# A change to a kernel

A Trainium2 kernel in raw Bass. Each change is traced through the code before it is run; then its result is given, and at the end why.

## The inputs

From the reference program:

~~~python
kernel_name = 'mk_vit_tower_d1_tok_img1024_r4_604493'
~~~

The reference program's inputs, by name, type and shape:

~~~text
x: float32 [8, 3, 256, 256]
L0_tok_scharr: float32 [2, 1, 3, 3]
L0_attn_Wq: float32 [256, 256]
L0_attn_bq: float32 [256]
L0_attn_Wk: float32 [256, 256]
L0_attn_bk: float32 [256]
L0_attn_Wv: float32 [256, 256]
L0_attn_bv: float32 [256]
L0_ffn_Wg: float32 [8, 256]
L0_ffn_W1: float32 [8, 1024, 256]
L0_ffn_b1: float32 [8, 1024]
L0_ffn_Wo: float32 [256, 512]
L0_ffn_bo: float32 [256]
~~~

## The kernel

This version passes the check below. Parts that the changes do not touch are left out, as marked.

~~~python
from contextlib import ExitStack
import concourse.bass as bass
from concourse import mybir
F32 = mybir.dt.float32
F32R = mybir.dt.float32r
BF16 = mybir.dt.bfloat16
I32 = mybir.dt.int32
U32 = mybir.dt.uint32
ALU = mybir.AluOpType
ACT = mybir.ActivationFunctionType
AX = mybir.AxisListType
# ... lines 12 to 17 stand in the diff
HEAD = SIZE // 16
EXPERTS, TOP = 8, 2
H = 512
KH = H // P
REGION = IMAGES * SIZE + P
MAX_TILES = (IMAGES * SIZE * TOP + EXPERTS * (P - 1)) // P
LEAST_TILES = IMAGES * SIZE * TOP // P
ROWS = (EXPERTS + 1) * REGION
# ... lines 26 to 32 stand in the diff
def shape_constants():
    import numpy as np
    c = np.zeros((P, C_ALL), np.float32)
    r = np.arange(P)
    c[:, C_ID:C_ID + P] = np.eye(P)
    c[:, C_UP:C_UP + P] = r[:, None] == r[None, :] - 1
    c[:, C_DOWN:C_DOWN + P] = r[:, None] == r[None, :] + 1
    c[:, C_MASK:C_MASK + P] = np.where(r[:, None] // HEAD == r[None, :] // HEAD, 0.0, NEVER)
    c[:, C_BEFORE:C_BEFORE + P] = r[:, None] < r[None, :]
    c[:, C_IOTA:C_IOTA + EXPERTS] = np.arange(EXPERTS)
# ... lines 43 to 55 stand in the diff
    def overlaid(whole, *parts):
        with nc.sbuf_tensor(whole[0], [P, whole[1]], whole[2]) as tensor:
            pass
        tensors = [sb(name, [P, words], dt) for name, words, dt in parts]
        rest = whole[1] - sum(words for _, words, _ in parts)
        sb(f"{whole[0]}_rest", [P, rest])
# ... lines 62 to 76 stand in the diff
    GW = SIZE + 2
    gray_hi = w1_lo[:, LAST:LAST + 2 * GW].rearrange("p (t c) -> p t c", t=2)
    gray_lo = w1_lo[:, LAST + 2 * GW:LAST + 4 * GW].rearrange("p (t c) -> p t c", t=2)
    halo_in = w1_lo[0:9, LAST + 4 * GW:LAST + 4 * GW + 2 * SIZE].rearrange("p (t c) -> p t c", t=2)
    halo_w = w1_hi[0:9, LAST:LAST + 4 * P].rearrange("p (t k o) -> p t k o", t=2, k=2)
    front_w, _, late_1 = overlaid(("front_w", 6 * 2 * P + 2 * 2 * KD * D, F32R), ("below", 2 * KH * D, F32R), ("late_1", 2 * H, F32))
# ... lines 83 to 88 left out
    shared = sb("shared", [P, EXPERTS * 2 * H])
    xs_img = shared[:, 0:3072].rearrange("p (b c t w) -> p b c t w", b=2, c=3, t=2)
    gray = shared[:, 3072:3584].rearrange("p (t w) -> p t w", t=2)
    xn1 = shared[:, 3584:4096].rearrange("p (t w) -> p t w", t=2)
    stage = shared[:, 4096:7168].rearrange("p (b w) -> p b w", b=NS)
# ... lines 94 to 118 stand in the diff
    sumT = [a.rearrange("p (g k t) -> p g k t", g=2, k=KH) for a in (front_w[:, 2 * KH * D:2 * KH * D + 2 * H], xT[:, :])]
    cst = sb("cst", [P, C_UP])
    ident = cst[:, C_ID:C_ID + P]
    before = sb("before", [P, P], BF16)
    ones = sb("ones", [P, P], BF16)
    bv_all = sb("bv_all", [P, D])
    bo_all = sb("bo_all", [P, D])
# ... lines 126 to 131 left out
    mv = sb("mv", [P, 2, 2, 2])
    vare = sb("vare", [P, 2, 2])
    rstd = sb("rstd", [P, 2, 2])
    neg_half = sb("neg_half", [P, 2])
# ... lines 136 to 147 left out
    best_f = sb("best_f", [P, 2, TOP])
    chosen_all = sb("chosen_all", [P, TILES, TOP, EXPERTS], BF16)
# ... lines 150 to 152 left out
    weight = sb("weight", [P, TILES * TOP])
    wsum = sb("wsum", [P, 2])
    place = sb("place", [P, 2, EXPERTS])
# ... lines 156 to 177 stand in the diff
    ps_conv = bank[0:2]
    ps_xT, ps_q, ps_k, ps_v, ps_s, ps_pv = bank[2:8]
    ps_rank, ps_xn2T, ps_gate, ps_pT = ps_q, ps_k, ps_s, ps_pv
# ... lines 181 to 184 left out
    ps_y = bank[0:2]
    S = {n: sem(n) for n in (
        "consts_in taps_in halo_taps_in qkv_in small_in regions_zeroed pads_set bf_set "
        "before_made bands_made bands_split halo_made qkv_hi qkv_split band_hi "
        "gray_first gray_made gray_hi_made gray_split conv_done edge_made h_made "
# ... lines 190 to 198 stand in the diff
    stage_in = [sem(f"stage_in{i}") for i in range(NS)]
    scattered = [sem(f"scattered{i}") for i in range(2)]
# ... lines 201 to 207 stand in the diff
    CHUNKS = EXPERTS * KD
    EARLY = IMAGES
    def live(u):
        return 0 <= u < IMAGES
    def three(k_range):
# ... lines 213 to 221 stand in the diff
    def _(sp):
        def load_image(u):
            if u >= 2:
                sp.wait_ge(S["gray_made"], u - 1)
            sp.dma_start(xs_img[:, u % 2], x[u].rearrange("c (t p) w -> p c t w", p=P)).then_inc(x_in[u % 2], 16)
        sp.dma_start(cst[:, :], consts[:, 0:C_UP]).then_inc(S["consts_in"], 16)
        sp.dma_start(early, consts[:, C_UP:C_ALL]).then_inc(S["consts_in"], 16)
        load_image(0)
        sp.dma_start(stage_qkv[:, 0], wqT.rearrange("(k p) e -> p k e", p=P)).then_inc(S["qkv_in"], 16)
        sp.dma_start(stage_qkv[:, 1], wkT.rearrange("(k p) e -> p k e", p=P)).then_inc(S["qkv_in"], 16)
        sp.dma_start(stage_qkv[:, 2], wvT.rearrange("(k p) e -> p k e", p=P)).then_inc(S["qkv_in"], 16)
# ... lines 233 to 241 stand in the diff
        def load_chunk(c):
            if c == 2:
                sp.wait_ge(S["qkv_split"], 3)
            if c >= NS:
                sp.wait_ge(S["w1_lo_made"], c - NS + 1)
# ... lines 247 to 260 left out
        for s in range(STEPS):
            if live(s - 4):
                u = s - 4
                sp.wait_ge(S["res_made"], 2 * (u + 1))
# ... lines 265 to 274 left out
            if s == IMAGES:
                sp.wait_ge(S["xT_done"], IMAGES)
                sp.wait_ge(S["h_made"], 2 * IMAGES)
                sp.wait_ge(S["w1_lo_made"], EARLY)
# ... lines 279 to 284 left out
        u = IMAGES - 1
        sp.wait_ge(S["res_made"], 2 * (u + 1))
        sp.dma_start(resid[u * SIZE:(u + 1) * SIZE, :].rearrange("(t p) w -> p t w", p=P),
                             h_all[:, u % 4]).then_inc(res_stored[u % 4], 16)
# ... lines 289 to 328 stand in the diff
    def _(act):
        act.dma_start(taps[:, :], scharr.rearrange("k o a b -> (k o a b)").partition_broadcast(P)).then_inc(S["taps_in"], 16)
        for c in range(3):
            with nc.allow_non_contiguous_dma(reason="18 values"):
                act.dma_start(htap[3 * c:3 * c + 3, 0, :], scharr.rearrange("k o a b -> b (k o a)")).then_inc(S["halo_taps_in"], 16)
        def gray_first(u):
# ... lines 335 to 337 left out
            act.activation(gray, xs_img[:, u % 2, 0], ACT.Copy, scale=GRAY[0]).then_inc(S["gray_first"], 1)
        def gray_high(u):
# ... lines 340 to 342 left out
            act.activation(gray_hi[:, :, 1:1 + SIZE], gray, ACT.Copy).then_inc(S["gray_hi_made"], 1)
# ... lines 344 to 350 left out
        def split_high(c, staged, ready, loads):
            act.wait_ge(ready, loads)
            act.activation(w1_hi[:, c * 2 * H:(c + 1) * 2 * H], staged, ACT.Copy).then_inc(S["w1_hi_made"], 1)
        def split_late(c):
            split_high(c, late[(c - EARLY) % 2], late_in[(c - EARLY) % 2], 16 * ((c - EARLY) // 2 + 1))
        gray_first(0)
        act.wait_ge(S["bands_made"], 6)
        act.activation(band[:, 0], band_raw, ACT.Copy).then_inc(S["band_hi"], 1)
        gray_high(0)
        act.dma_start(bv_all[:, :], bv.partition_broadcast(P)).then_inc(S["small_in"], 16)
        act.dma_start(bo_all[:, :], bo.partition_broadcast(P)).then_inc(S["small_in"], 16)
# ... lines 362 to 430 left out
        def e_high(j, p, first=False):
            act.wait_ge(S["e_T"], j + 1)
# ... lines 433 to 436 left out
        def e_sigmoid(j, p, first=False):
            act.wait_ge(S["e_b_made"], j + 1)
            if not first:
                act.wait_ge(S["e_out_made"], j - 1)
            act.activation(e_sig[:, p], e_b[:, p], ACT.Sigmoid).then_inc(S["e_sig_made"], 1)
        e_high(0, 0, True)
        e_high(1, 1, True)
        act.wait_ge(res_stored[3], 16 * IMAGES // 4)
# ... lines 445 to 447 left out
        def two_tiles(i):
            e_high(2 * i + 1, 1)
            e_sigmoid(2 * i, 0)
            e_high(2 * i + 2, 0)
            e_sigmoid(2 * i + 1, 1)
# ... lines 453 to 463 stand in the diff
            if not first:
# ... lines 465 to 485 stand in the diff
        def split_low(c, staged):
            pool.wait_ge(S["w1_hi_made"], c + 1)
            cols = slice(c * 2 * H, (c + 1) * 2 * H)
            pool.tensor_tensor(w1_lo[:, cols], staged, w1_hi[:, cols].bitcast(F32), ALU.subtract)\
                .then_inc(S["w1_lo_made"], 1)
        steps = 0
        def inverse_deviation(norm, u, moments, made):
            nonlocal steps
            pool.wait_ge(S[moments], u + 1)
            pool.tensor_scalar(vare[:, norm], mv[:, norm, :, 1], EPS_LN, None, ALU.add).then_inc(S["pool_step"], 1)
            steps += 1
            pool.wait_ge(S["pool_step"], steps)
            pool.tensor_tensor(rstd[:, norm], vare[:, norm], neg_half[:, :], ALU.pow).then_inc(S[made], 1)
        pool.memset(neg_half[:, :], -0.5).then_inc(S["pool_step"], 1)
        steps += 1
        pool.wait_ge(S["pool_step"], steps)
        def scatter(u):
            pool.wait_ge(S["places_made"], u + 1)
            for t in range(2):
                for k in range(TOP):
                    pool.indirect_dma_start(
                        rows_in, bass.IndirectOffsetOnAxis(ap=place_i[:, 2 * u + t, k:k + 1], axis=0),
                        xn2[:, u % 2, t, :], None).then_inc(scattered[u % 2], 16)
        def load_late(c):
            pool.dma_start(late[(c - EARLY) % 2], w1_chunk(c)).then_inc(late_in[(c - EARLY) % 2], 16)
        for s in range(STEPS):
# ... lines 512 to 515 left out
            if s == IMAGES + 1:
                pool.wait_ge(S["pv_done"], IMAGES)
                pool.wait_ge(S["v_done"], IMAGES)
                load_late(EARLY)
                load_late(EARLY + 1)
            if live(s - 3) and not live(s):
                scatter(s - 3)
            if live(s):
# ... lines 524 to 555 stand in the diff
        def mark(ins):
            nonlocal steps
            steps += 1
            ins.then_inc(S["dve_step"], 1)
        def settle():
            dve.wait_ge(S["dve_step"], steps)
        def step(ins):
            mark(ins)
            settle()
# ... lines 565 to 574 left out
        for dy, diagonal in ((0, early[:, 0:P]), (1, ident), (2, early[:, P:2 * P])):
            for k in range(2):
                for dx in range(3):
                    w = taps[:, 9 * k + 3 * dy + dx:9 * k + 3 * dy + dx + 1]
                    b = band_raw[:, 3 * k + dx, :]
                    if dy == 0:
                        last = dve.tensor_scalar(b, diagonal, w, None, ALU.mult)
                    else:
                        last = dve.scalar_tensor_tensor(b, diagonal, w, b, ALU.mult, ALU.add)
                    if dy == 2:
                        last.then_inc(S["bands_made"], 1)
# ... lines 586 to 599 left out
        dve.tensor_tensor(band[:, 1], band_raw, band[:, 0].bitcast(F32), ALU.subtract).then_inc(S["bands_split"], 1)
# ... lines 601 to 617 left out
        def moments(norm, made):
            settle()
            for t in range(2):
                last = dve.bn_aggr(mv[:, norm, t, :], stats[:, norm, t, :])
            last.then_inc(S[made], 1)
# ... lines 623 to 629 stand in the diff
            dve.wait_ge(S["edge_made"], 2 * u + t + 1)
            if u >= 4:
                dve.wait_ge(res_stored[u % 4], 16 * (u // 4))
            dve.tensor_tensor(h_all[:, u % 4, t], edge[:, t, 0], edge[:, t, 1], ALU.add).then_inc(S["h_made"], 1)
# ... lines 634 to 650 left out
        def top_best():
            settle()
            for t in range(2):
                last = dve.max(best[:, t, :], gprob[:, t, :])
            mark(last)
        def top_which():
            settle()
            for t in range(2):
                last = dve.max_index(best_at[:, t, :], best[:, t, :], gprob[:, t, :])
            mark(last)
            mark(dve.tensor_tensor(den[:, :], best[:, :, 0], best[:, :, 1], ALU.add))
        def top_which_f():
            settle()
            mark(dve.tensor_copy(best_f[:, :, :], best_at[:, :, 0:TOP]))
            mark(dve.tensor_scalar(den[:, :], den[:, :], EPS_TOP, None, ALU.add))
        def top_chosen(u):
            settle()
            iota = cst[:, C_IOTA:C_IOTA + EXPERTS].unsqueeze(1).unsqueeze(1).broadcast_to([P, 2, TOP, EXPERTS])
# ... lines 669 to 674 stand in the diff
                mark(dve.tensor_copy(earlier[:, 0, :], earlier[:, 2, :]))
            settle()
            mark(dve.tensor_tensor(hit[:, :, :], chosen_all[:, 2 * u:2 * u + 2, 0, :], chosen_all[:, 2 * u:2 * u + 2, 1, :], ALU.add))
            mark(dve.tensor_tensor(weights_at(u), best[:, :, 0:TOP], pairs(den, TOP), ALU.mult))
# ... lines 679 to 681 left out
        def top_all(u):
            settle()
            dve.tensor_tensor(earlier[:, 2, :], earlier[:, 1, :], hit[:, 1, :], ALU.add).then_inc(S["hits_made"], 1)
# ... lines 685 to 688 left out
        def add_bias(u):
            settle()
            h = h_all[:, u % 4]
            for t in range(2):
                dve.scalar_tensor_tensor(h[:, t], bo_all[:, :], wsum[:, t:t + 1], h[:, t],
                                         ALU.mult, ALU.add).then_inc(S["res_made"], 1)
# ... lines 695 to 705 left out
        for s in range(STEPS):
# ... lines 707 to 775 left out
            if live(s - 1):
# ... lines 777 to 780 left out
                for t in range(2):
                    last = dve.tensor_tensor_reduce(masked[:, t], ps_s[:, t * P:(t + 1) * P], cst[:, C_MASK:C_MASK + P],
                                                    1.0, NEVER, ALU.add, ALU.max, smax[:, t:t + 1])
                step(last)
                dve.tensor_scalar(nsmax[:, :], smax[:, :], -1.0, None, ALU.mult).then_inc(S["masked_made"], 1)
# ... lines 786 to 791 left out
            if live(s - 1):
# ... lines 793 to 797 left out
                dve.tensor_tensor(v_sb, ps_v[:, :].rearrange("p (t e) -> p t e", t=2),
                                  bv_all[:, :].unsqueeze(1).broadcast_to([P, 2, D]), ALU.add).then_inc(S["v_made"], 1)
            if gated and new:
                topk_places(s - 3)
        dve.wait_ge(S["count_done"], 1)
        rows_of_expert = ps_count
        dve.tensor_tensor(pad_f[:, :], rows_of_expert[0:1], cst[0:1, C_BASE:C_BASE + EXPERTS], ALU.add)
        step(dve.tensor_scalar(tiles_i[:, 0], rows_of_expert, float(P - 1), None, ALU.add))
        dve.tensor_copy(pad_i[:, :], pad_f[:, :]).then_inc(S["pads_set"], 1)
        add_bias(IMAGES - 1)
# ... lines 808 to 821 stand in the diff
        dve.tensor_scalar(tab_w[:, :], need, float(KD), None, ALU.add)
# ... lines 823 to 845 stand in the diff
            off = dve.value_load(tab_b[0:1, ds(j, 1)], min_val=0, max_val=(EXPERTS - 1) * 2 * H)
            dve.wait_ge(S["e_b_done"], j + 1)
            if not first:
                dve.wait_ge(S["e_sig_made"], j - 1)
            dve.tensor_tensor(e_b[:, p], ps_b[p][:, :], b1_all[:, ds(off + H, H)], ALU.add).then_inc(S["e_b_made"], 1)
            dve.wait_ge(S["e_a_done"], j + 1)
            dve.tensor_tensor(e_a[:, p], ps_a[p][:, :], b1_all[:, ds(off, H)], ALU.add).then_inc(S["e_a_read"], 1)
            dve.wait_ge(S["e_a_read"], j + 1)
# ... lines 854 to 862 stand in the diff
        def two_tiles(i):
            e_low(2 * i + 1, 1)
# ... lines 865 to 910 stand in the diff
            pe.wait_ge(S["gray_split"], u + 1)
            if u >= 1:
                pe.wait_ge(S["edge_made"], 2 * u + t - 1)
            for k in range(2):
                dst = ps_conv[t][:, k * SIZE:(k + 1) * SIZE]
# ... lines 916 to 921 left out
                last = pe.matmul(dst, halo_w[:, t, k, :], halo_in[:, t, :], start=False, stop=True)
            last.then_inc(S["conv_done"], 1)
        def project(u, w, ps, done):
            for m in range(KD):
                for n, (g, f, k) in enumerate(three(range(KD))):
                    last = pe.matmul(ps[:, m * SIZE:(m + 1) * SIZE], wqkv[w][:, g, k, m * P:(m + 1) * P],
                                     xT_f[:, f, k, :], start=(n == 0), stop=(n == 3 * KD - 1))
            last.then_inc(S[done], 1)
        def gate(u):
            pe.wait_ge(S["xn2T_made"], u + 1)
            pe.wait_ge(S["masked_made"], min(u + 2, IMAGES))
            for t in range(2):
                for k in range(KD):
                    last = pe.matmul(ps_gate[:, t * EXPERTS:(t + 1) * EXPERTS], xn2T[:, k, t * P:(t + 1) * P],
                                     wg_sb[:, k, :], start=(k == 0), stop=(k == KD - 1))
            last.then_inc(S["gate_done"], 1)
        def attend(u):
            pe.wait_ge(S["pT_made"], u + 1)
            pe.wait_ge(S["v_made"], u + 1)
            for t in range(2):
                last = pe.matmul(ps_pv[:, t * D:(t + 1) * D], probsT[:, t], v_sb[:, t], start=True, stop=True)
# ... lines 943 to 952 left out
        for s in range(STEPS):
            if live(s):
                conv(s, 0)
            if live(s - 1):
# ... lines 957 to 960 left out
                for k in range(KD):
                    for t in range(2):
                        last = pe.transpose(ps_xT[:, k * SIZE + t * P:k * SIZE + (t + 1) * P],
# ... lines 964 to 967 left out
            if live(s - 2):
# ... lines 969 to 972 left out
                for t in range(2):
                    last = pe.transpose(ps_pT[:, t * P:(t + 1) * P], probs[:, t], ident)
# ... lines 975 to 981 left out
            if live(s - 1):
# ... lines 983 to 993 left out
                for t in range(2):
                    for n, (g, f, k) in enumerate(three(range(KD))):
                        last = pe.matmul(ps_v[:, t * D:(t + 1) * D], xT_f[:, g, k, t * P:(t + 1) * P],
# ... lines 997 to 1004 left out
                for t in range(2):
                    for m in range(KD):
                        last = pe.matmul(ps_s[:, t * P:(t + 1) * P], qT[:, m, t * P:(t + 1) * P],
# ... lines 1008 to 1011 left out
            if live(s - 2):
# ... lines 1013 to 1016 left out
                for k in range(KD):
                    for t in range(2):
                        last = pe.transpose(ps_xn2T[:, k * SIZE + t * P:k * SIZE + (t + 1) * P],
# ... lines 1020 to 1022 left out
        def e_transpose(j, p, loaded, first=False):
# ... lines 1024 to 1026 left out
            for k in range(KD):
                last = pe.transpose(ps_et[p][:, k * P:(k + 1) * P], e_in[:, p, k * P:(k + 1) * P], ident)
# ... lines 1029 to 1031 left out
        def e_product(j, p, need, first=False):
# ... lines 1033 to 1035 left out
            for ps, col, done, read in ((ps_b[p], H, "e_b_done", "e_b_made"), (ps_a[p], 0, "e_a_done", "e_a_read")):
                if not first:
                    pe.wait_ge(S[read], j - 1)
                for n, (g, f, k) in enumerate(three(range(KD))):
                    last = pe.matmul(ps[:, :], xT_e[:, p, g, k, :], (w1_hi, w1_lo)[f][:, ds(off + k * 2 * H + col, H)],
# ... lines 1041 to 1048 left out
        with pe.Fori(1, MAX_TILES // 2) as i:
            need = [chunks_for(2 * i + p) for p in range(2)]
# ... lines 1051 to 1055 left out
        def c_transpose(t, b, p, first=False):
# ... lines 1057 to 1059 left out
            for k in range(KH):
                last = pe.transpose(ps_ct[p][:, k * P:(k + 1) * P], weighed[:, b, k * P:(k + 1) * P], ident)
            last.then_inc(S["c_T"], 1)
        def c_product(t, p, first=False):
            pe.wait_ge(S["c_split"], t + 1)
            if not first:
                pe.wait_ge(S["c_out"], t - 1)
            for n, (g, f, k) in enumerate(three(range(KH))):
                last = pe.matmul(ps_y[p][:, 0:D], sumT[p][:, g, k, :], wo_h[:, f, k, :],
                                 start=(n == 0), stop=(n == 3 * KH - 1))
            last.then_inc(S["c_y"], 1)
        pe.wait_ge(S["wo_split"], 1)
# ... lines 1072 to 1084 left out
def kernel(x, L0_tok_scharr, L0_attn_Wq, L0_attn_bq, L0_attn_Wk, L0_attn_bk, L0_attn_Wv, L0_attn_bv,
# ... lines 1086 to 1089 left out
    def laid(a, *axes):
        a = np.asarray(a)
        return np.ascontiguousarray(a.transpose(*axes) if axes else a)
    arrays = {
        "x": laid(x), "scharr": laid(L0_tok_scharr),
# ... lines 1095 to 1101 stand in the diff
    out = nc.dram_tensor("out", (TILES * P, D), mb.dt.float32, kind="ExternalOutput").ap()
    build(nc, out=out, **aps)
    r = run_bass_kernel_spmd(nc, [arrays], core_ids=[0])
    return r.results[0]["out"].reshape(IMAGES, SIZE, D)
~~~

## The check

Each version is built for the chip and then run in the instruction-level simulator with its race detector on. The run must end, and the outputs must be finite and agree with the reference within bounds. A version can fail by a data race, a semaphore race, a deadlock, NaN or inf, wrong values, a read of memory that it has not written, or a refusal by the build. The simulator fills memory that was never written with NaN and refuses most reads of bytes that still belong to an earlier tile.

## Change 1, to the kernel above

~~~diff
--- before.py
+++ after.py
@@ -12,6 +12,7 @@
 P = 128
 IMAGES, CHANNELS, SIZE = 8, 3, 256
 D = 256
+ROW = D + 2
 KD = D // P
 TILES_IN_IMAGE = SIZE // P
 TILES = IMAGES * TILES_IN_IMAGE
@@ -26,7 +27,7 @@
 EPS_LN, EPS_TOP = 1e-5, 1e-9
 GRAY = (0.2989, 0.587, 0.114)
 NEVER = -3.0e38
-C_ID, C_MASK, C_IOTA, C_BASE, C_SEL, C_TILE = 0, 128, 256, 264, 272, 274
+C_ID, C_MASK, C_IOTA, C_BASE, C_SEL, C_TOKEN, C_TILE = 0, 128, 256, 264, 272, 274, 276
 C_UP = C_TILE + MAX_TILES
 C_DOWN, C_BEFORE = C_UP + P, C_UP + 2 * P
 C_ALL = C_UP + 3 * P
@@ -43,13 +44,21 @@
     c[:, C_BASE:C_BASE + EXPERTS] = np.arange(EXPERTS) * REGION
     c[:9, C_SEL] = [1, 1, 1, 0, 0, 0, 1, 1, 1]
     c[:9, C_SEL + 1] = [0, 0, 0, 1, 1, 1, 0, 0, 0]
+    c[:, C_TOKEN:C_TOKEN + 2] = TOP * (r[:, None] + P * np.arange(2)[None, :])
     c[:, C_TILE:C_TILE + MAX_TILES] = np.arange(MAX_TILES)
     return c
-def build(nc, x, scharr, wqT, wkT, wvT, bq, bk, bv, wgT, w1T, b1, woT, bo, consts, zeros, out):
+def pad_rows():
+    import numpy as np
+    n = (EXPERTS + MAX_TILES - LEAST_TILES) * P
+    rows = np.zeros((n, ROW), np.float32)
+    rows[:, D] = -1
+    rows[:, D + 1] = TOP * IMAGES * SIZE - 1 + np.arange(n)
+    return rows
+def build(nc, x, scharr, wqT, wkT, wvT, bq, bk, bv, wgT, w1T, b1, woT, bo, consts, pads, out):
     ctx = ExitStack()
     with ctx:
-        _build(nc, ctx, x, scharr, wqT, wkT, wvT, bq, bk, bv, wgT, w1T, b1, woT, bo, consts, zeros, out)
-def _build(nc, ctx, x, scharr, wqT, wkT, wvT, bq, bk, bv, wgT, w1T, b1, woT, bo, consts, zeros, out):
+        _build(nc, ctx, x, scharr, wqT, wkT, wvT, bq, bk, bv, wgT, w1T, b1, woT, bo, consts, pads, out)
+def _build(nc, ctx, x, scharr, wqT, wkT, wvT, bq, bk, bv, wgT, w1T, b1, woT, bo, consts, pads, out):
     ds = bass.ds
     def sb(name, shape, dt=F32):
         return ctx.enter_context(nc.sbuf_tensor(name, shape, dt))
@@ -62,15 +71,17 @@
         return tensor, *tensors
     def sem(name):
         return ctx.enter_context(nc.semaphore(name))
-    rows_in = nc.dram_tensor("rows_in", (ROWS, D), F32, kind="Internal").ap()
-    rows_gated = nc.dram_tensor("rows_gated", (2 * MAX_TILES * P, H), F32, kind="Internal").ap()
+    rows_in = nc.dram_tensor("rows_in", (ROWS, ROW), F32, kind="Internal").ap()
+    rows_gated = nc.dram_tensor("rows_gated", (TOP * IMAGES * SIZE + (EXPERTS + MAX_TILES - LEAST_TILES) * P, H), F32,
+                               kind="Internal").ap()
     resid = nc.dram_tensor("resid", (TILES * P, D), F32, kind="Internal").ap()
     WE = KD * 2 * H
     LAST = (EXPERTS - 1) * WE
     NB = 4
-    w1_hi, top1, res_in = overlaid(("w1_hi", EXPERTS * WE, F32R), ("top1", TILES * H, F32), ("res_in", TILES * D, F32))
-    w1_lo, top2, result_all, weighed_all = overlaid(
-        ("w1_lo", EXPERTS * WE, F32R), ("top2", TILES * H, F32), ("result", NB * D, F32), ("weighed", NB * H, F32))
+    w1_hi, gated_even, res_mid = overlaid(("w1_hi", EXPERTS * WE, F32R), ("gated_even", TILES * H, F32),
+                                          ("res_mid", (TILES - 2 * NB) * D, F32))
+    w1_lo, gated_odd, result_all, weighed_all = overlaid(
+        ("w1_lo", EXPERTS * WE, F32R), ("gated_odd", TILES * H, F32), ("result", NB * D, F32), ("weighed", NB * H, F32))
     assert TILES * (H + D) <= LAST and TILES * H + NB * (H + D) <= LAST
     result = result_all[:, :].rearrange("p (b d) -> p b d", b=NB)
     weighed = weighed_all[:, :].rearrange("p (b h) -> p b h", b=NB)
@@ -94,25 +105,29 @@
     stage_qkv = shared[:, 6656:8192].rearrange("p (w k e) -> p w k e", w=3, k=KD)
     edge = shared[:, 7168:8192].rearrange("p (t k w) -> p t k w", t=2, k=2)
     b1_all = shared[:, :]
-    work = sb("work", [P, 5888])
+    work = sb("work", [P, 5896])
     h_all = work[:, 0:2048].rearrange("p (b t w) -> p b t w", b=4, t=2)
-    xn2 = work[:, 2048:3072].rearrange("p (b t w) -> p b t w", b=2, t=2)
-    xn2T = work[:, 3072:3584].rearrange("p (k n) -> p k n", k=KD)
-    qT = work[:, 3584:4096].rearrange("p (k n) -> p k n", k=KD)
-    kT = work[:, 4096:4608].rearrange("p (k n) -> p k n", k=KD)
-    v_sb = work[:, 4608:5120].rearrange("p (t w) -> p t w", t=2)
-    masked = work[:, 5120:5376].rearrange("p (t w) -> p t w", t=2)
-    probs = work[:, 5376:5632].rearrange("p (t w) -> p t w", t=2)
-    probsT = work[:, 5632:5888].rearrange("p (t w) -> p t w", t=2)
+    xn2 = work[:, 2048:2048 + 4 * ROW].rearrange("p (b t w) -> p b t w", b=2, t=2)
+    xn2T = work[:, 3080:3592].rearrange("p (k n) -> p k n", k=KD)
+    qT = work[:, 3592:4104].rearrange("p (k n) -> p k n", k=KD)
+    kT = work[:, 4104:4616].rearrange("p (k n) -> p k n", k=KD)
+    v_sb = work[:, 4616:5128].rearrange("p (t w) -> p t w", t=2)
+    masked = work[:, 5128:5384].rearrange("p (t w) -> p t w", t=2)
+    probs = work[:, 5384:5640].rearrange("p (t w) -> p t w", t=2)
+    probsT = work[:, 5640:5896].rearrange("p (t w) -> p t w", t=2)
     band_raw = work[:, 2048:2048 + 6 * P].rearrange("p (q o) -> p q o", q=6)
-    late = (work[:, 4608:4608 + 2 * H], late_1[:, :])
+    late = (work[:, 4616:4616 + 2 * H], late_1[:, :])
     early = work[:, 2816:2816 + 3 * P]
-    wo_raw = work[:, 4608:4608 + KH * D].rearrange("p (k e) -> p k e", k=KH)
-    e_in = work[:, 0:2 * D].rearrange("p (b d) -> p b d", b=2)
-    e_b = work[:, 512:512 + 2 * H].rearrange("p (b h) -> p b h", b=2)
-    e_sig = work[:, 1536:1536 + 2 * H].rearrange("p (b h) -> p b h", b=2)
-    e_a = work[:, 2560:2560 + 2 * H].rearrange("p (b h) -> p b h", b=2)
-    e_out = work[:, 3584:3584 + 2 * H].rearrange("p (b h) -> p b h", b=2)
+    wo_raw = work[:, 4616:4616 + KH * D].rearrange("p (k e) -> p k e", k=KH)
+    e_in = work[:, 0:2 * ROW].rearrange("p (b d) -> p b d", b=2)
+    e_b = work[:, 520:520 + 2 * H].rearrange("p (b h) -> p b h", b=2)
+    e_sig = work[:, 1544:1544 + 2 * H].rearrange("p (b h) -> p b h", b=2)
+    e_a = work[:, 2568:2568 + 2 * H].rearrange("p (b h) -> p b h", b=2)
+    e_out = work[:, 3592:3592 + 2 * H].rearrange("p (b h) -> p b h", b=2)
+    tile_expert = work[:, 5640:5640 + MAX_TILES]
+    real_i, real_at = (work[0:1, 5680 + n * 2:5682 + n * 2].bitcast(I32) for n in range(2))
+    e_goal, e_to = work[:, 5684:5686], work[:, 5686:5688].bitcast(I32)
+    res_first, res_last = late_1[:, :], work[:, 4616:4616 + NB * D]
     xT = sb("xT", [P, 2 * KD * SIZE], F32R)
     xT_f = xT[:, :].rearrange("p (g k n) -> p g k n", g=2, k=KD)
     xT_e = xT[:, :].rearrange("p (b g k n) -> p b g k n", b=2, g=2, k=KD)
@@ -156,22 +171,16 @@
     placed = sb("placed", [P, 2, TOP, EXPERTS])
     place_f = sb("place_f", [P, 2, TOP])
     place_i = sb("place_i", [P, TILES, TOP], I32)
-    gated_i = sb("gated_i", [P, TILES, TOP], I32)
     tiles_i = sb("tiles_i", [P, 2, EXPERTS], I32)
     tiles_f = sb("tiles_f", [P, EXPERTS])
     one8 = sb("one8", [P, EXPERTS])
     ends = sb("ends", [P, EXPERTS])
-    shift = sb("shift", [P, EXPERTS])
-    shifts = work[:, 4328:4328 + TILES * TOP * EXPERTS].rearrange("p (n e) -> p n e", e=EXPERTS)
-    shift_of = work[:, 4296:4328]
-    passed, passed_n = (work[0:1, 3072 + n * 512:3072 + n * 512 + MAX_TILES * EXPERTS].rearrange("p (j e) -> p j e", e=EXPERTS)
+    passed, passed_n = (work[:, 3080 + n * 512:3080 + n * 512 + MAX_TILES * EXPERTS].rearrange("p (j e) -> p j e", e=EXPERTS)
                         for n in range(2))
-    expert_of, start_of, tiles_in, rows_before, need = (work[0:1, 4096 + n * 40:4096 + n * 40 + MAX_TILES] for n in range(5))
+    start_of, tiles_in, rows_before, need = (work[0:1, 4104 + n * 40:4104 + n * 40 + MAX_TILES] for n in range(4))
     tab_row = sb("tab_row", [1, MAX_TILES], I32)
     tab_w = sb("tab_w", [1, MAX_TILES], I32)
     tab_b = sb("tab_b", [1, MAX_TILES], I32)
-    tab_out = work[0:1, 5632:5632 + MAX_TILES].bitcast(I32)
-    real_i, real_at = (work[0:1, 5672 + n * 2:5674 + n * 2].bitcast(I32) for n in range(2))
     pad_f = sb("pad_f", [1, EXPERTS])
     pad_i = sb("pad_i", [1, EXPERTS], I32)
     bank = [ctx.enter_context(nc.psum_tensor(f"bank{i}", [P, 512], F32)) for i in range(8)]
@@ -190,9 +199,9 @@
         "mv1_made rstd1_made xn1_made xT_done xT_hi_made xT_split q_done k_done v_done q_made k_made v_made "
         "s_done masked_made probs_made pT_done pT_made pv_done srec_made h2_made mv2_made rstd2_made xn2_made "
         "xn2T_done xn2T_made gate_done logit_made gexp_made hits_made rank_done rank_read places_made "
-        "res_made gated_places_made out_rows_made count_done tables_made padded b1_in wo_in wo_hi wo_split w1_hi_made w1_lo_made "
+        "res_made count16_made count_done tables_made padded b1_in wo_in wo_hi wo_split w1_hi_made w1_lo_made "
         "e_T e_hi e_split e_b_done e_a_done e_b_made e_sig_made e_a_read e_out_made "
-        "c_res c_first c_sum c_T c_hi c_split c_y c_out dve_step pool_step").split()}
+        "res_first_in res_mid_in res_last_in c_first c_sum c_T c_hi c_split c_y c_out dve_step pool_step").split()}
     x_in = [sem(f"x_in{i}") for i in range(2)]
     late_in = [sem(f"late_in{i}") for i in range(2)]
     halo_moved = [sem(f"halo_moved{i}") for i in range(2)]
@@ -201,7 +210,7 @@
     res_stored = [sem(f"res_stored{i}") for i in range(4)]
     e_loaded = [sem(f"e_loaded{i}") for i in range(2)]
     e_stored = [sem(f"e_stored{i}") for i in range(2)]
-    c_loaded = [[sem(f"c_loaded{k}_{i}") for i in range(NB)] for k in range(TOP)]
+    c_loaded = [sem(f"c_loaded{i}") for i in range(NB)]
     c_stored = [sem(f"c_stored{i}") for i in range(NB)]
     block = ctx.enter_context(nc.Block())
     STEPS = IMAGES + 3
@@ -213,9 +222,12 @@
         return [(g, f, k) for k in k_range for g, f in ((0, 0), (0, 1), (1, 0))]
     def w1_chunk(c):
         return w1T[(c % KD) * P:(c % KD + 1) * P, c // KD, :]
+    def gated_at(i, b):
+        return (gated_even, gated_odd)[b % 2], (NB // 2 * i + b // 2) * TOP * H
+    WO_PAIR = MAX_TILES // 4
     def zero_behind(queue, e):
         r = queue.value_load(pad_i[0:1, e:e + 1], min_val=0, max_val=ROWS - P)
-        queue.dma_start(rows_in[ds(r, P), :], zeros[:, 0:D]).then_inc(S["padded"], 16)
+        queue.dma_start(rows_in[ds(r, P), :], pads[e * P:(e + 1) * P, :]).then_inc(S["padded"], 16)
     def weight_of(t, k):
         return weight[:, ds(TOP * t + k, 1)]
     @block.sync
@@ -233,9 +245,7 @@
         load_image(1)
         def zero_region(n):
             r = EXPERTS * REGION + n * P
-            sp.dma_start(rows_in[r:r + P, :], zeros[:, 0:D]).then_inc(S["regions_zeroed"], 16)
-            r = (LEAST_TILES + n) * P
-            sp.dma_start(rows_gated[r:r + P, :], zeros).then_inc(S["regions_zeroed"], 16)
+            sp.dma_start(rows_in[r:r + P, :], pads[(EXPERTS + n) * P:(EXPERTS + n + 1) * P, :]).then_inc(S["regions_zeroed"], 16)
         def load_b1(experts):
             for e in experts:
                 sp.dma_start(b1_all[:, e * 2 * H:(e + 1) * 2 * H], b1[e].partition_broadcast(P)).then_inc(S["b1_in"], 16)
@@ -289,40 +299,60 @@
         sp.wait_ge(S["tables_made"], 1)
         for n in range(2):
             sp.wait_ge(scattered[n], 16 * 4 * IMAGES // 2)
-        sp.wait_ge(S["regions_zeroed"], 16 * 2 * (MAX_TILES - LEAST_TILES))
+        sp.wait_ge(S["regions_zeroed"], 16 * (MAX_TILES - LEAST_TILES))
         sp.wait_ge(S["padded"], 16 * EXPERTS)
         for n in range(3):
             sp.wait_ge(res_stored[n], 16 * IMAGES // 4)
+        def load_residual(start, end, place, signal):
+            sp.dma_start(place.rearrange("p (t d) -> p t d", d=D),
+                         resid[start * P:end * P, :].rearrange("(t p) d -> p t d", p=P)).then_inc(S[signal], 16)
         def load_rows(j, p):
             r = sp.value_load(tab_row[0:1, ds(j, 1)], min_val=0, max_val=ROWS - P)
             sp.dma_start(e_in[:, p, :], rows_in[ds(r, P), :]).then_inc(e_loaded[p], 16)
-        def store_rows(j, p):
-            r = sp.value_load(tab_out[0:1, ds(j, 1)], min_val=0, max_val=(2 * MAX_TILES - 1) * P)
-            sp.wait_ge(S["e_out_made"], j + 1)
-            sp.dma_start(rows_gated[ds(r, P), :], e_out[:, p, :]).then_inc(e_stored[p], 16)
         load_rows(0, 0)
         load_rows(1, 1)
-        sp.wait_ge(S["e_T"], 1)
+        sp.wait_ge(S["e_split"], 1)
         load_rows(2, 0)
-        sp.wait_ge(S["out_rows_made"], 1)
-        LOOPED = (MAX_TILES - 3) // 2
-        WO_AT = 2 * LOOPED // 3
-        for start, end in ((0, WO_AT), (WO_AT, LOOPED)):
+        WO_AT, RES_AT = (MAX_TILES - 3) // 6, (MAX_TILES - 3) // 3
+        for start, end in ((0, WO_AT), (WO_AT, RES_AT), (RES_AT, (MAX_TILES - 3) // 2)):
+            if start == WO_AT:
+                sp.wait_ge(S["w1_lo_made"], CHUNKS)
+                sp.dma_start(wo_raw, woT.rearrange("(k p) e -> p k e", p=P)).then_inc(S["wo_in"], 16)
+                load_residual(0, NB, res_first, "res_first_in")
+            if start == RES_AT:
+                sp.wait_ge(S["wo_split"], 1)
+                load_residual(TILES - NB, TILES, res_last, "res_last_in")
             with sp.Fori(start, end) as i:
                 for p in range(2):
-                    sp.wait_ge(S["e_T"], 2 * i + p + 2)
+                    sp.wait_ge(S["e_split"], 2 * i + p + 2)
                     load_rows(2 * i + p + 3, 1 - p)
-                    store_rows(2 * i + p, p)
-            if start == 0:
-                sp.wait_ge(S["w1_lo_made"], CHUNKS)
-                sp.dma_start(wo_raw, woT.rearrange("(k p) e -> p k e", p=P)).then_inc(S["wo_in"], 16)
-        for j in range(2 * LOOPED, MAX_TILES):
-            store_rows(j, j % 2)
-        with sp.Fori(0, TILES // NB) as i:
+        sp.wait_ge(S["count16_made"], 1)
+        counts = [sp.value_load(real_at[0:1, p:p + 1], min_val=16 * (LEAST_TILES // 2), max_val=16 * (MAX_TILES + 1) // 2)
+                  for p in range(2)]
+        for p in range(2):
+            sp.wait_ge(e_stored[p], counts[p])
+        def load_gated(i, b, first=False):
+            if not first:
+                sp.wait_ge(c_loaded[b], 16 * i)
+            rows, at = gated_at(i, b)
+            r = TOP * P * (NB * i + b)
+            sp.dma_start(rows[:, ds(at, TOP * H)],
+                         rows_gated[ds(r, TOP * P), :].rearrange("(p k) h -> p (k h)", k=TOP)).then_inc(c_loaded[b], 16)
+        def store_result(i, b):
+            sp.wait_ge(S["c_out"], NB * i + b + 1)
+            sp.dma_start(out[ds((NB * i + b) * P, P), :], result[:, b, :]).then_inc(c_stored[b], 16)
+        for b in range(NB):
+            load_gated(0, b, True)
+        load_residual(NB, TILES - NB, res_mid[:, :], "res_mid_in")
+        for b in range(NB):
+            load_gated(1, b)
+        with sp.Fori(0, TILES // NB - 2) as i:
             for b in range(NB):
-                t = NB * i + b
-                sp.wait_ge(S["c_out"], t + 1)
-                sp.dma_start(out[ds(t * P, P), :], result[:, b, :]).then_inc(c_stored[b], 16)
+                store_result(i, b)
+                load_gated(i + 2, b)
+        with sp.Fori(TILES // NB - 2, TILES // NB) as i:
+            for b in range(NB):
+                store_result(i, b)
         for b in range(NB):
             sp.wait_ge(c_stored[b], 16 * TILES // NB)
     @block.scalar
@@ -453,11 +483,12 @@
         for c in range(EARLY + 3, CHUNKS):
             two_tiles(c - EARLY - 2)
             split_late(c)
-        with act.Fori(CHUNKS - EARLY - 2, MAX_TILES // 2 - 1) as i:
+        with act.Fori(CHUNKS - EARLY - 2, WO_PAIR) as i:
             two_tiles(i)
         act.wait_ge(S["wo_in"], 16)
         act.activation(wo_h[:, 0], wo_raw, ACT.Copy).then_inc(S["wo_hi"], 1)
-        two_tiles(MAX_TILES // 2 - 1)
+        with act.Fori(WO_PAIR, MAX_TILES // 2) as i:
+            two_tiles(i)
         e_sigmoid(MAX_TILES - 1, 0)
         def c_high(t, p, first=False):
             act.wait_ge(S["c_T"], t + 1)
@@ -465,21 +496,22 @@
                 act.wait_ge(S["c_y"], t - 1)
             act.activation(sumT[p][:, 0], ps_ct[p][:, :].rearrange("p (k n) -> p k n", k=KH), ACT.Copy)\
                .then_inc(S["c_hi"], 1)
-        def c_first(t, b, at16):
-            act.wait_ge(c_loaded[0][b], at16)
-            act.activation(top1[:, ds(t * H, H)], top1[:, ds(t * H, H)], ACT.Copy, scale=weight_of(t, 0)).then_inc(S["c_first"], 1)
-        c_first(0, 0, 16)
+        def c_first(i, b):
+            t = NB * i + b
+            act.wait_ge(c_loaded[b], 16 * i + 16)
+            rows, at = gated_at(i, b)
+            act.activation(rows[:, ds(at, H)], rows[:, ds(at, H)], ACT.Copy, scale=weight_of(t, 0)).then_inc(S["c_first"], 1)
+        c_first(0, 0)
         for t in range(NB):
-            c_first(t + 1, (t + 1) % NB, 16 * ((t + 1) // NB + 1))
+            c_first((t + 1) // NB, (t + 1) % NB)
             c_high(t, t % 2, t < 2)
         with act.Fori(1, TILES // NB - 1) as i:
             for b in range(NB):
-                t = NB * i + b
-                c_first(t + 1, (b + 1) % NB, 16 * i + 16 * ((b + 1) // NB + 1))
-                c_high(t, b % 2)
+                c_first(i + (b + 1) // NB, (b + 1) % NB)
+                c_high(NB * i + b, b % 2)
         for t in range(TILES - NB, TILES):
             if t + 1 < TILES:
-                c_first(t + 1, (t + 1) % NB, 16 * ((t + 1) // NB + 1))
+                c_first((t + 1) // NB, (t + 1) % NB)
             c_high(t, t % 2)
     @block.gpsimd
     def _(pool):
@@ -524,32 +556,19 @@
                 inverse_deviation(0, s, "mv1_made", "rstd1_made")
             if s < EARLY:
                 split_low(s, stage[:, s % NS, :])
-        for c in range(EARLY, CHUNKS):
+        def split_late(c):
             split_low(c, late[(c - EARLY) % 2])
             if c + 2 < CHUNKS:
                 pool.wait_ge(S["w1_lo_made"], c + 1)
                 load_late(c + 2)
-        pool.wait_ge(S["gated_places_made"], 1)
-        counts = [pool.value_load(real_at[0:1, p:p + 1], min_val=16 * (LEAST_TILES // 2), max_val=16 * (MAX_TILES + 1) // 2)
-                  for p in range(2)]
-        for p in range(2):
-            pool.wait_ge(e_stored[p], counts[p])
-            pool.tensor_tensor(vare[:, p], neg_half[:, :], neg_half[:, :], ALU.add)
-        def load_residual(q):
-            if q > 0:
-                pool.wait_ge(S["c_res"], 16 * q)
-            pool.dma_start(res_in[:, q * NB * D:(q + 1) * NB * D].rearrange("p (t d) -> p t d", t=NB),
-                           resid[q * NB * P:(q + 1) * NB * P, :].rearrange("(t p) d -> p t d", p=P)).then_inc(S["c_res"], 16)
-        for t in range(TILES):
-            if t >= NB:
-                for k in range(TOP):
-                    pool.wait_ge(c_loaded[k][t % NB], 16 * (t // NB))
-            for k, rows in enumerate((top1, top2)):
-                pool.indirect_dma_start(
-                    rows[:, t * H:(t + 1) * H], None, rows_gated[0:MAX_TILES * P, :],
-                    bass.IndirectOffsetOnAxis(ap=gated_i[:, t, k:k + 1], axis=0)).then_inc(c_loaded[k][t % NB], 16)
-            if t % NB == NB // 2:
-                load_residual(t // NB)
+        for c in range(EARLY, EARLY + 3):
+            split_late(c)
+        for j in range(MAX_TILES):
+            pool.wait_ge(S["e_out_made"], j + 1)
+            pool.indirect_dma_start(rows_gated, bass.IndirectOffsetOnAxis(ap=e_to[:, j % 2:j % 2 + 1], axis=0),
+                                    e_out[:, j % 2, :], None).then_inc(e_stored[j % 2], 16)
+            if j % 2 and EARLY + 3 + j // 2 < CHUNKS:
+                split_late(EARLY + 3 + j // 2)
     @block.vector
     def _(dve):
         steps = 0
@@ -623,7 +642,7 @@
         def normalise(norm, dst, rows, u, have, made):
             dve.wait_ge(S[have], u + 1)
             for t in range(2):
-                last = dve.tensor_scalar(dst[:, t, :], rows[:, t, :], mv[:, norm, t, 0:1], rstd[:, norm, t:t + 1],
+                last = dve.tensor_scalar(dst[:, t, 0:D], rows[:, t, :], mv[:, norm, t, 0:1], rstd[:, norm, t:t + 1],
                                          ALU.subtract, ALU.mult)
             last.then_inc(S[made], 1)
         def edge_sum(u, t):
@@ -669,6 +688,8 @@
             mark(dve.tensor_tensor(chosen_all[:, 2 * u:2 * u + 2], iota,
                                    best_f[:, :, :].unsqueeze(3).broadcast_to([P, 2, TOP, EXPERTS]), ALU.is_equal))
             mark(dve.reciprocal(den[:, :], den[:, :]))
+            dve.tensor_copy(xn2[:, u % 2, :, D], best_f[:, :, 0])
+            dve.tensor_scalar(xn2[:, u % 2, :, D + 1], cst[:, C_TOKEN:C_TOKEN + 2], float(TOP * u * SIZE), None, ALU.add)
         def top_hit(u):
             if u >= 1:
                 dve.wait_ge(S["rank_done"], u)
@@ -808,14 +829,15 @@
         step(dve.tensor_scalar(tiles_i[:, 1], tiles_i[:, 0], P.bit_length() - 1, None, ALU.logical_shift_right))
         step(dve.tensor_copy(tiles_f[:, :], tiles_i[:, 1]))
         step(dve.tensor_tensor_scan(ends[:, :], one8[:, :], tiles_f[:, :], 0.0, ALU.mult, ALU.add))
-        whole = [1, MAX_TILES, EXPERTS]
-        tile_no = cst[0:1, C_TILE:C_TILE + MAX_TILES]
+        whole = [P, MAX_TILES, EXPERTS]
+        tile_no = cst[:, C_TILE:C_TILE + MAX_TILES]
         step(dve.tensor_tensor(passed, tile_no.unsqueeze(2).broadcast_to(whole),
-                               ends[0:1, :].unsqueeze(1).broadcast_to(whole), ALU.is_ge))
-        step(dve.tensor_tensor(passed_n, passed, tiles_f[0:1, :].unsqueeze(1).broadcast_to(whole), ALU.mult))
-        step(dve.tensor_reduce(expert_of, passed, AX.X, ALU.add))
-        step(dve.tensor_reduce(start_of, passed_n, AX.X, ALU.add))
-        step(dve.tensor_tensor(tiles_in, tile_no, start_of, ALU.subtract))
+                               ends[:, :].unsqueeze(1).broadcast_to(whole), ALU.is_ge))
+        step(dve.tensor_tensor(passed_n, passed, tiles_f[:, :].unsqueeze(1).broadcast_to(whole), ALU.mult))
+        step(dve.tensor_reduce(tile_expert, passed, AX.X, ALU.add))
+        expert_of = tile_expert[0:1, :]
+        step(dve.tensor_reduce(start_of, passed_n[0:1], AX.X, ALU.add))
+        step(dve.tensor_tensor(tiles_in, tile_no[0:1], start_of, ALU.subtract))
         step(dve.tensor_scalar(rows_before, tiles_in, float(P), None, ALU.mult))
         dve.scalar_tensor_tensor(tab_row[:, :], expert_of, float(REGION), rows_before, ALU.mult, ALU.add)
         step(dve.tensor_scalar(need, expert_of, float(EXPERTS - 1), float(KD), ALU.min, ALU.mult))
@@ -823,23 +845,17 @@
         dve.tensor_scalar(tab_b[:, :], expert_of, float(EXPERTS - 1), float(2 * H), ALU.min, ALU.mult)\
            .then_inc(S["tables_made"], 1)
         dve.wait_ge(S["tables_made"], 1)
-        step(dve.tensor_scalar(start_of, expert_of, float(EXPERTS), float(MAX_TILES * P), ALU.is_ge, ALU.mult))
-        dve.scalar_tensor_tensor(tab_out[:, :], tile_no, float(P), start_of, ALU.mult, ALU.add).then_inc(S["out_rows_made"], 1)
-        step(dve.tensor_tensor(shift[:, :], ends[:, :], tiles_f[:, :], ALU.subtract))
-        step(dve.scalar_tensor_tensor(shift[:, :], shift[:, :], float(P), cst[:, C_BASE:C_BASE + EXPERTS], ALU.mult, ALU.subtract))
-        each = [P, TILES * TOP, EXPERTS]
-        step(dve.tensor_tensor(shifts, chosen_all[:, :, :, :].rearrange("p t k e -> p (t k) e"),
-                               shift[:, :].unsqueeze(1).broadcast_to(each), ALU.mult))
-        step(dve.tensor_reduce(shift_of, shifts, AX.X, ALU.add))
-        dve.tensor_tensor(gated_i[:, :, :].rearrange("p t k -> p (t k)"), place_i[:, :, :].rearrange("p t k -> p (t k)"),
-                          shift_of, ALU.add)
         dve.tensor_scalar(real_i[:, 0:1], ends[0:1, EXPERTS - 1:EXPERTS], 1.0, None, ALU.add)
         step(dve.tensor_copy(real_i[:, 1:2], ends[0:1, EXPERTS - 1:EXPERTS]))
         dve.tensor_scalar(real_at[:, :], real_i[:, :], 1, 4, ALU.logical_shift_right, ALU.logical_shift_left)\
-           .then_inc(S["gated_places_made"], 1)
+           .then_inc(S["count16_made"], 1)
         dve.wait_ge(S["b1_in"], 16 * EXPERTS)
-        def e_low(j, p):
+        def e_low(j, p, first=False):
             dve.wait_ge(S["e_hi"], j + 1)
+            if not first:
+                dve.wait_ge(S["e_out_made"], j - 1)
+            dve.scalar_tensor_tensor(e_goal[:, p:p + 1], e_in[:, p, D:D + 1], tile_expert[:, ds(j, 1)], e_in[:, p, D + 1:D + 2],
+                                     ALU.not_equal, ALU.add)
             dve.tensor_tensor(xT_e[:, p, 1], ps_et[p][:, 0:KD * P].rearrange("p (k n) -> p k n", k=KD),
                               xT_e[:, p, 0].bitcast(F32), ALU.subtract).then_inc(S["e_split"], 1)
         def e_gate(j, p, stored, first=False):
@@ -854,9 +870,11 @@
             dve.wait_ge(S["e_sig_made"], j + 1)
             if not first:
                 dve.wait_ge(e_stored[p], stored)
+            dve.wait_ge(S["e_split"], j + 1)
+            dve.tensor_copy(e_to[:, p:p + 1], e_goal[:, p:p + 1])
             dve.tensor_tensor(e_out[:, p], e_a[:, p], e_sig[:, p], ALU.mult).then_inc(S["e_out_made"], 1)
-        e_low(0, 0)
-        e_low(1, 1)
+        e_low(0, 0, True)
+        e_low(1, 1, True)
         e_gate(0, 0, 0, True)
         e_low(2, 0)
         e_gate(1, 1, 0, True)
@@ -865,46 +883,48 @@
             e_gate(2 * i, 0, 16 * i)
             e_low(2 * i + 2, 0)
             e_gate(2 * i + 1, 1, 16 * i)
-        with dve.Fori(1, MAX_TILES // 2 - 1) as i:
+        with dve.Fori(1, WO_PAIR) as i:
             two_tiles(i)
         dve.wait_ge(S["wo_hi"], 1)
         dve.tensor_tensor(wo_h[:, 1], wo_raw, wo_h[:, 0].bitcast(F32), ALU.subtract).then_inc(S["wo_split"], 1)
-        two_tiles(MAX_TILES // 2 - 1)
+        with dve.Fori(WO_PAIR, MAX_TILES // 2) as i:
+            two_tiles(i)
         e_gate(MAX_TILES - 1, 0, 16 * (MAX_TILES // 2))
-        def c_sum(t, b, loaded):
-            dve.wait_ge(c_loaded[1][b], loaded)
-            dve.wait_ge(S["c_first"], t + 1)
-            at = ds(t * H, H)
-            dve.scalar_tensor_tensor(weighed[:, b], top2[:, at], weight_of(t, 1), top1[:, at], ALU.mult, ALU.add)\
-               .then_inc(S["c_sum"], 1)
+        def c_sum(i, b):
+            dve.wait_ge(c_loaded[b], 16 * i + 16)
+            dve.wait_ge(S["c_first"], NB * i + b + 1)
+            rows, at = gated_at(i, b)
+            dve.scalar_tensor_tensor(weighed[:, b], rows[:, ds(at + H, H)], weight_of(NB * i + b, 1), rows[:, ds(at, H)],
+                                     ALU.mult, ALU.add).then_inc(S["c_sum"], 1)
         def c_low(t, p):
             dve.wait_ge(S["c_hi"], t + 1)
             dve.tensor_tensor(sumT[p][:, 1], ps_ct[p][:, :].rearrange("p (k n) -> p k n", k=KH),
                               sumT[p][:, 0].bitcast(F32), ALU.subtract).then_inc(S["c_split"], 1)
-        def c_result(t, b, turn, first=False):
-            dve.wait_ge(S["c_y"], t + 1)
-            dve.wait_ge(S["c_res"], turn)
+        def c_result(i, b, rows, signal, first=False):
+            dve.wait_ge(S["c_y"], NB * i + b + 1)
+            dve.wait_ge(S[signal], 16)
             if not first:
-                dve.wait_ge(c_stored[b], turn - 16)
-            dve.tensor_tensor(result[:, b], ps_y[b % 2][:, 0:D], res_in[:, ds(t * D, D)], ALU.add).then_inc(S["c_out"], 1)
-        c_sum(0, 0, 16)
+                dve.wait_ge(c_stored[b], 16 * i)
+            dve.tensor_tensor(result[:, b], ps_y[b % 2][:, 0:D], rows, ALU.add).then_inc(S["c_out"], 1)
+        LAST_GROUP = TILES // NB - 1
+        c_sum(0, 0)
         for t in range(NB + 1):
-            c_sum(t + 1, (t + 1) % NB, 16 * ((t + 1) // NB + 1))
+            c_sum((t + 1) // NB, (t + 1) % NB)
             c_low(t, t % 2)
             if t >= 1:
-                c_result(t - 1, t - 1, 16, True)
-        with dve.Fori(1, TILES // NB - 1) as i:
+                c_result(0, t - 1, res_first[:, (t - 1) * D:t * D], "res_first_in", True)
+        with dve.Fori(1, LAST_GROUP) as i:
             for b in range(NB):
-                t = NB * i + b + 1
-                c_sum(t + 1, (b + 2) % NB, 16 * i + 16 * ((b + 2) // NB + 1))
-                c_low(t, (b + 1) % 2)
-                c_result(t - 1, b, 16 * i + 16)
-        for t in range(TILES - NB + 1, TILES):
+                c_sum(i + (b + 2) // NB, (b + 2) % NB)
+                c_low(NB * i + b + 1, (b + 1) % 2)
+                c_result(i, b, res_mid[:, ds((NB * i + b - NB) * D, D)], "res_mid_in")
+        for b in range(NB):
+            t = NB * LAST_GROUP + b + 1
             if t + 1 < TILES:
-                c_sum(t + 1, (t + 1) % NB, 16 * ((t + 1) // NB + 1))
-            c_low(t, t % 2)
-            c_result(t - 1, (t - 1) % NB, 16 * ((t - 1) // NB + 1))
-        c_result(TILES - 1, NB - 1, 16 * (TILES // NB))
+                c_sum((t + 1) // NB, (t + 1) % NB)
+            if t < TILES:
+                c_low(t, t % 2)
+            c_result(LAST_GROUP, b, res_last[:, b * D:(b + 1) * D], "res_last_in")
     @block.tensor
     def _(pe):
         def conv(u, t):
@@ -1095,7 +1115,7 @@
         "wqT": laid(L0_attn_Wq, 1, 0), "wkT": laid(L0_attn_Wk, 1, 0), "wvT": laid(L0_attn_Wv, 1, 0),
         "bq": laid(L0_attn_bq), "bk": laid(L0_attn_bk), "bv": laid(L0_attn_bv),
         "wgT": laid(L0_ffn_Wg, 1, 0), "w1T": laid(L0_ffn_W1, 2, 0, 1), "b1": laid(L0_ffn_b1),
-        "woT": laid(L0_ffn_Wo, 1, 0), "bo": laid(L0_ffn_bo), "consts": shape_constants(), "zeros": np.zeros((P, H), np.float32),
+        "woT": laid(L0_ffn_Wo, 1, 0), "bo": laid(L0_ffn_bo), "consts": shape_constants(), "pads": pad_rows(),
     }
     nc = bacc.Bacc("TRN2", target_bir_lowering=False, num_devices=1)
     aps = {n: nc.dram_tensor(n, a.shape, mb.dt.from_np(a.dtype), kind="ExternalInput").ap() for n, a in arrays.items()}
~~~

### Trace

1. Hunks in order.
- Constants: `ROW = D + 2` = 258; `C_TOKEN` = 274, `C_TILE` = 276; `pad_rows` replaces `zeros`.
- DRAM: `rows_in` is 258 wide; `rows_gated` has 4096 + 15*128 = 6016 rows.
- Overlays: `gated_even`/`res_mid` in `w1_hi`, `gated_odd` in `w1_lo`.
- `work`: 5896 words, most views moved. New `tile_expert`, `e_goal`, `e_to`, `res_first = late_1`, `res_last`.
- Tables: `shift*`, `gated_i`, `tab_out` removed; `passed` covers 128 partitions.
- Semaphores: `count16_made`, three `res_*_in`, one `c_loaded` list.
- sync: paced by `e_split`; loads residuals and gated rows, without `store_rows`.
- scalar: `WO_PAIR` = 9 splits the loop; `c_first(i, b)`.
- gpsimd: late splits interleave with a scatter per tile.
- vector: `xn2` tags, table changes, `e_goal`/`e_to`, residual reads from three places.

2. Sizes: `MAX_TILES` = 5112//128 = 39, `LEAST_TILES` = 32, `TILES` = 16. Do the scatter targets stay in bounds? A pad row has tag -1 and base 4095+n. `not_equal` adds 1, giving 4096+n, with n at most 1919: row 6015, the last of 6016. A real row goes to 2*token or 2*token+1, so at most 4095. The tags come from `best_f[:, :, 0]`, behind the `settle()` of `top_chosen`, and `scatter` waits `places_made`, raised later on the in-order Vector queue. In bounds, and written before use.

3. Moved views in `work`. `e_b` is 520:1544, which now reaches 8 words into `h_all` slot 3 (1536:2048). Can DVE write `e_b[:, 1]` while the last residual store still reads slot 3? SP waits only `res_stored[n]` for n in 0..2. ACT has `act.wait_ge(res_stored[3], 16 * IMAGES // 4)` printed ahead of the `two_tiles` definition. `e_gate(0, 0, 0, True)` contains `dve.wait_ge(S["e_sig_made"], j + 1)`, so DVE gets to `e_gate(1, 1)` only after sigmoid 0. The call of sigmoid 0 is in lines left out or in `two_tiles`, and every printed place lies behind the ACT wait. That covers the eight words.

4. `e_sig` is 1544:2568 and reaches `xn2` slot 1 (2564:3080). SP waits both `scattered[n]` before `load_rows(0, 0)`, and e_T, e_b and sigmoid all descend from that load. `e_in` 0:516 touches slots 0 and 1, both waited by SP. `e_a` 2568:3592, `e_out` 3592:4616 and `late[0]` 4616:5640 adjoin without overlap. `tile_expert` 5640:5679, counts 5680:5684, `e_goal` and `e_to` up to 5688 lie in the old `probsT`, whose PE readers precede `count_done` on the PE queue. No fault here.

5. `e_goal`/`e_to` handshake. `e_low` reads `e_in` before the `e_split` increment; SP reloads that slot only after `sp.wait_ge(S["e_split"], 2 * i + p + 2)`: for i=0, p=0 it waits 2, tile 1's split, and refills slot 1 with tile 3. `e_gate` waits `e_stored[p]`, then `dve.wait_ge(S["e_split"], j + 1)`, then copies `e_to`; this also covers the same-engine read after write, which the Trainium skill's VectorE page says needs a semaphore. The pool scatter waits `e_out_made`. For j=38, `stored` = 16*19 = 304, stores 0..36 even. Counts agree.

6. Could the queues deadlock? `CHUNKS` = 16, `EARLY` = 8. Pool splits chunks 8, 9, 10, then 11 after store 1, up to 15 after store 9. ACT splits chunk 11 after `two_tiles(1)`, which needs tile 4's transpose and `e_b` of tile 3. Tile 3's gate needs only stores 0 and 1, issued before pool waits for chunk 11. SP at `WO_AT` = 6 has loaded tiles up to 14 and waits for 16 chunks, met after store 9. At `RES_AT` = 12 it has loaded tile 26; `wo_split` follows DVE pair 8, needing tile 18. The chain moves forward, given ordinary expert counts; the PE chunk waits are partly left out.

7. Gated rows: even and odd halves hold 16*512 = 8192 words, `res_mid` ends at 10240, below `LAST` = 7*2048 = 14336. SP waits for all real tiles in `e_stored`, so only expert-7 weights remain in use by surplus tiles. Surplus scatters go to rows 4096 and up, reads to rows below 4096. How finely the detector treats an indirect destination is not shown. No finding rests on this.

8. Residual homes: `res_first, res_last = late_1[:, :], work[:, 4616:4616 + NB * D]`. Who else owns the bytes of `late_1`? The overlay puts `below` first, 2*KH*D = 2048 words, then `late_1`, 1024 words: `front_w` words 2048:3072. The unchanged line `sumT = [... for a in (front_w[:, 2 * KH * D:2 * KH * D + 2 * H], xT[:, :])]` gives `sumT[0]` = `front_w` words 2048:3072. These are the same bytes. Before the change `late_1` was dead by the combine phase; now it must hold residual tiles 0..3 through it.

9. Following the writes. SP issues `load_residual(0, NB, res_first, "res_first_in")` between loops; the only printed wait on `res_first_in` is in DVE's `c_result`. ACT's `c_high(0, 0, True)` waits `c_T` >= 1 and writes `sumT[0][:, 0]`, words 2048:2560. Is this ordered after the DMA's write? ACT waited `wo_in`, a different DMA issued just before. The Trainium skill's DMA page states that two DMAs on one queue are not ordered and a DMA's own completion semaphore shows that its data landed. SP itself never waits `res_first_in`. `c_T` comes from PE after `c_sum` and `c_loaded`, again other DMAs. DVE's first wait on `res_first_in` is in `c_result(0, 0)`, at t=1, after `c_low(0)` has written words 2560:3072. So no wait on `res_first_in` stands between DMA write and ACT write.

10. A second pair. At t=1 DVE runs `c_sum(0, 2)`, `c_low(1)`, then `c_result(0, 0, res_first[:, 0:256])`. ACT's `c_high(2, 0)` waits `c_T` >= 3, which follows that `c_sum`, and `c_y` >= 1. Neither requires `c_result(0, 0)` to have read, yet it writes words 2048:2560, where that result reads 2048:2304. This is a write against an unordered read. Even with lucky timing, the residual was replaced by transposed sums, so the first four output tiles would be wrong.

11. The others: `res_last` is loaded after `wo_split`, when `wo_raw` is dead, and `res_mid` has its own range. Only `res_first` collides.

12. Ranking: the overlap of `res_first` with `sumT[0]` is certain. Its first effect may be the unordered pair of the residual DMA write and ACT's `c_high(0, 0)` write, met before any output comparison. Wrong values would follow if the detector did not stop the run. The forecast is a data race.

Verdict before the run: it fails with a data race (chance of passing: 4 in 100).

### Result

The version read memory that it had not written, or went out of bounds.

~~~text
RuntimeError: Attempt to read data for sbuf tensor late_1 (id: 17) accessed memory that's potentially conflicting with
  - front_w (line 66, 
~~~

## Trying a fix

Steps 8 to 10 found it: the message, cut after "line 66", names late_1, the residual home, and front_w, through which sumT[0] overwrites it. sumT[0] needs other F32R words; w1_hi below LAST has them, and res_first stays loaded early.

~~~diff
--- before.py
+++ after.py
@@ -79,6 +79,6 @@
     LAST = (EXPERTS - 1) * WE
     NB = 4
-    w1_hi, gated_even, res_mid = overlaid(("w1_hi", EXPERTS * WE, F32R), ("gated_even", TILES * H, F32),
-                                          ("res_mid", (TILES - 2 * NB) * D, F32))
+    w1_hi, gated_even, res_mid, sum_even = overlaid(("w1_hi", EXPERTS * WE, F32R), ("gated_even", TILES * H, F32),
+                                                    ("res_mid", (TILES - 2 * NB) * D, F32), ("sum_even", 2 * H, F32R))
     w1_lo, gated_odd, result_all, weighed_all = overlaid(
         ("w1_lo", EXPERTS * WE, F32R), ("gated_odd", TILES * H, F32), ("result", NB * D, F32), ("weighed", NB * H, F32))
@@ -132,5 +132,5 @@
     xT_f = xT[:, :].rearrange("p (g k n) -> p g k n", g=2, k=KD)
     xT_e = xT[:, :].rearrange("p (b g k n) -> p b g k n", b=2, g=2, k=KD)
-    sumT = [a.rearrange("p (g k t) -> p g k t", g=2, k=KH) for a in (front_w[:, 2 * KH * D:2 * KH * D + 2 * H], xT[:, :])]
+    sumT = [a.rearrange("p (g k t) -> p g k t", g=2, k=KH) for a in (sum_even[:, :], xT[:, :])]
     cst = sb("cst", [P, C_UP])
     ident = cst[:, C_ID:C_ID + P]
~~~

sum_even takes words 10240 to 11264 of w1_hi, below LAST at 14336, so the overlay keeps its total. Its first write follows c_T, which the tensor queue raises behind every expert product, and surplus tiles read only expert 7. Nothing printed then writes late_1 after the residual load. What remains is a fault hidden behind this read, such as surplus scatters beside gated loads or a wrong tag, but the run had already reached the combine phase. Chance of passing: 83 in 100.

The patched version passed the check.

The run confirms that moving `sumT[0]` off the words of `late_1` is enough; the patched version was not run on a chip. It cures the fault and adds no wait. It gives up 1024 spare words of `w1_hi` and no part of the change; the code shows no second place to mend. The forecast's "had already reached the combine phase" was an inference: the message names no instruction, though this pass supports it. The patch also rests on lines left out: the calls that place every expert product ahead of the first `c_transpose` on the tensor queue are not printed.

## Why change 1 failed

The rule that decides the case comes from the check: most reads of bytes that still belong to another tensor are refused. Here `late_1` is a second name for words 2048:3072 of `front_w`. That the refused read is the one in `c_result(0, 0)` is likely.

Before the change `late_1` served only chunk staging, finished before `sumT[0]` was written.

A chip would be harmed too (not run): by the code, the residual is overwritten before `c_result(0, 0)`.

The trace in hindsight. Steps 8 and 10 reached the cause. Step 12 went wrong: it ranked "the unordered pair of the residual DMA write and ACT's `c_high(0, 0)` write" first and weighed only a race against wrong values.

It assumed, without checking, that the detector would stop at that write pair, and left out the check's own clause refusing most reads of bytes that "still belong to an earlier tile". The load and the read go by `late_1`, the `sumT[0]` writes by `front_w`. `c_low(0, 0)` waits `c_hi` and comes before `c_result(0, 0)` on DVE's queue, so ACT's write of words 2048:2560 always precedes that read of 2048:2304. The read therefore conflicts whenever the residual load has landed before ACT's write.

Of the missing orderings in steps 9 and 10, step 10's stands by the printed waits. The run did not report it as a race. The patched version has neither pair, since the bytes no longer meet.

Step 4 names the old `probsT`, 5632:5888, and its range does hold `tile_expert`, the counts, `e_goal` and `e_to`; the view that matters in this version is the new one, 5640:5896, and it holds them too.

To carry over. When a change gives an overlaid buffer a new, longer use, list every view of the whole tensor on the same words, and check whether a write under one name falls between the load and the read under the other. If it does, forecast the ownership refusal, and a race too where no wait orders the accesses.
